# A change to a kernel

A Trainium2 kernel in raw Bass. Each change is traced through the code before it is run; then its result is given, and at the end why.

## The inputs

From the reference program:

~~~python
kernel_name = 'mk_cond_resid_d1_seqx_r2_0a40cd'
_drawn_inputs = setup_inputs
def setup_inputs(seed: int=0):
    np.random.seed(seed)
    _w = jnp.asarray
    def _rec_inputs():
        import jax
        import jax.numpy as jnp
        _rk = jax.random.key(seed)
        x = -0.000125 + 0.9999 * jax.random.normal(jax.random.fold_in(_rk, 1), (8, 512, 512), jnp.float32)
        _lenS = 512 - jax.random.randint(jax.random.fold_in(_rk, 7), (8,), 0, max(1, 512 // 4) + 1, jnp.int32)
        _lenS2 = 512 - jax.random.randint(jax.random.fold_in(_rk, 8), (8,), 0, max(1, 512 // 4) + 1, jnp.int32)
        cond_1024 = -0.00493535 + 1.00056 * jax.random.normal(jax.random.fold_in(_rk, 11), (8, 512), jnp.float32)
        return (x, cond_1024)
    x, cond_1024 = _rec_inputs()
    def _L0_cond_setup():
        import jax, jax.numpy as jnp
        import numpy as np
        INPUT_DIM = 512
        LATENT_DIM = 512
        key = jax.random.key(seed)
        ks = jax.random.split(key, 8)
        B, T = (64, 256)
        concat_dim = INPUT_DIM + LATENT_DIM
        s = lambda fan_in: 1.0 / np.sqrt(fan_in)
        return {'x': jax.random.normal(ks[0], (B, T, INPUT_DIM), dtype=jnp.float32), 'h0': jax.random.normal(ks[1], (B, LATENT_DIM), dtype=jnp.float32), 'w_W': jax.random.uniform(ks[2], (concat_dim, 2 * LATENT_DIM), jnp.float32, -s(concat_dim), s(concat_dim)), 'w_b': jax.random.uniform(ks[3], (2 * LATENT_DIM,), jnp.float32, -s(concat_dim), s(concat_dim)), 'wx_W': jax.random.uniform(ks[4], (INPUT_DIM, LATENT_DIM), jnp.float32, -s(INPUT_DIM), s(INPUT_DIM)), 'wx_b': jax.random.uniform(ks[5], (LATENT_DIM,), jnp.float32, -s(INPUT_DIM), s(INPUT_DIM)), 'wh_W': jax.random.uniform(ks[6], (LATENT_DIM, LATENT_DIM), jnp.float32, -s(LATENT_DIM), s(LATENT_DIM)), 'wh_b': jax.random.uniform(ks[7], (LATENT_DIM,), jnp.float32, -s(LATENT_DIM), s(LATENT_DIM))}
    _L0_cond_all = _L0_cond_setup()
    _L0_cond_in = {k: v for k, v in _L0_cond_all.items() if k in ('w_W', 'w_b', 'wx_W', 'wx_b', 'wh_W', 'wh_b')}
    del _L0_cond_all
    return {'x': x, 'cond_1024': cond_1024, 'L0_cond_w_W': _L0_cond_in['w_W'], 'L0_cond_w_b': _L0_cond_in['w_b'], 'L0_cond_wx_W': _L0_cond_in['wx_W'], 'L0_cond_wx_b': _L0_cond_in['wx_b'], 'L0_cond_wh_W': _L0_cond_in['wh_W'], 'L0_cond_wh_b': _L0_cond_in['wh_b']}
def setup_inputs(seed=0):
    import zlib
    import numpy as np
    out = dict(_drawn_inputs(seed))
    spreads = {}
    factors = {'L0_cond_w_b': 25.789, 'L0_cond_wx_b': 2.765, 'L0_cond_wh_b': 5.617}
    for name, (base, spread) in spreads.items():
        noise = np.random.default_rng([zlib.crc32(name.encode()), seed]).standard_normal(out[name].shape)
        drawn = base * np.exp(spread * noise) if base else spread * noise
        out[name] = jnp.asarray(drawn.astype(out[name].dtype))
    for name, factor in factors.items():
        out[name] = (out[name] * factor).astype(out[name].dtype)
    return out
~~~

## The kernel

This version passes the check below. Lines that stand in the diff are not repeated here, as marked.

~~~python
import concourse.bass as bass
from concourse import mybir
from contextlib import ExitStack
F32 = mybir.dt.float32
ALU = mybir.AluOpType
# ... lines 6 to 15 stand in the diff
    STEPS = 16
# ... lines 17 to 35 stand in the diff
    HALF = REGION + 2
    ctx = ExitStack()
    with ctx:
        def sb(name, shape, dt=F32):
            return ctx.enter_context(nc.sbuf_tensor(name, shape, dt))
        def sem(name):
            return ctx.enter_context(nc.semaphore(name))
# ... lines 43 to 108 stand in the diff
        def held(eng, value):
            return value if isinstance(value, int) else eng.snap(value)
        @block.sync
        def _(sp):
# ... lines 113 to 285 stand in the diff
                dve.wait_ge(z_ready[o], nxt)
# ... lines 287 to 369 stand in the diff
    from concourse.bass_utils import run_bass_kernel_spmd
    x, cond = np.asarray(x), np.asarray(cond_1024)
    w_W, wx_W, wh_W = np.asarray(L0_cond_w_W), np.asarray(L0_cond_wx_W), np.asarray(L0_cond_wh_W)
    w_b, wx_b, wh_b = np.asarray(L0_cond_w_b), np.asarray(L0_cond_wx_b), np.asarray(L0_cond_wh_b)
# ... lines 374 to 405 stand in the diff
    return np.ascontiguousarray(got.reshape(B, T, D))
~~~

## The check

Each version is built for the chip and then run in the instruction-level simulator with its race detector on. The run must end, and the outputs must be finite and agree with the reference within bounds. A version can fail by a data race, a semaphore race, a deadlock, NaN or inf, wrong values, a read of memory that it has not written, or a refusal by the build. The simulator fills memory that was never written with NaN and refuses most reads of bytes that still belong to an earlier tile.

## Change 1, to the kernel above

~~~diff
--- before.py
+++ after.py
@@ -6,10 +6,9 @@
 ACT = mybir.ActivationFunctionType
 P = 128
 Q = 32
-def build(nc, x, h0, w_h, w_x, b_x, b_h, out):
+def build(nc, x, h0, w_h, w_x, b_x, b_h, x_rows, out):
     KC, T, B = x.shape[1], x.shape[2], x.shape[3]
     GATES = 3
-    R, M, Z = range(GATES)
     HALVES = 2
     HC = KC // HALVES
     HB = HC * B
@@ -17,19 +16,22 @@
     RING = 4
     BLOCKS = T // STEPS
     TOK = STEPS * B
-    UNITS = HALVES * GATES * HC
-    S = STEPS - 1
     TILES = P // Q
-    COLS = GATES * P
-    x_list = [(u, k) for u in range(UNITS) for k in range(KC)]
-    X_EACH = len(x_list) // STEPS
-    X_UNITS = RING * X_EACH // KC
-    X_ENDS = [[u for u, k in x_list[X_EACH * s:X_EACH * (s + 1)] if k == KC - 1] for s in range(STEPS)]
-    RM_A = (0, P, 0)
-    RMZ_B = (P, P + P // 2, 1)
-    Z_A = (2 * P + P // 2, P // 2, 2)
-    GROUP_BANKS = 3
-    WX_PARTS = 6
+    GROUPS = T // RING
+    GT = RING * B
+    PER_BLOCK = STEPS // RING
+    SLOTS = 2
+    W = HC * Q
+    COLS = HALVES * GATES * W
+    RM_AT = [0, 4 * W]
+    Z_AT = [2 * W, 3 * W]
+    M_AT = [0, 5 * W]
+    M = [0, 1]
+    R = [1, 0]
+    RM_BANK = [0, 2]
+    Z_BANK = [1, 3]
+    X_BANK = 4
+    ROWS = Q // B
     PAIR = 2
     TRI = 3
     REGION = HB * TRI
@@ -43,66 +45,58 @@
         def halves(name):
             return [sem(f"{name}{o}") for o in range(HALVES)]
         x_sb = sb("x_sb", [P, KC, T * B])
-        x_next = sb("x_next", [P, RING, KC, TOK])
-        wx_step = sb("wx_step", [P, RING, X_EACH, P])
-        wx = sb("wx", [P, UNITS, KC, P])
+        x_grp = sb("x_grp", [P, KC, GT])
+        wx = sb("wx", [P, KC, TILES, COLS])
         wh = sb("wh", [P, KC, TILES, COLS])
-        bias_x = sb("bias_x", [P, UNITS])
-        bias_h = sb("bias_h", [P, KC])
-        xg = sb("xg", [P, 2, STEPS, UNITS, B])
+        bias_x = sb("bias_x", [P, COLS])
+        xs = sb("xs", [P, COLS])
+        xs_biased = sb("xs_biased", [P, COLS])
+        ahead = sb("ahead", [P, SLOTS, RING, COLS])
         h_0 = sb("h_0", [P, KC, B])
         h = sb("h", [P, RING, HALVES, HALF])
         y = sb("y", [P, 2, KC, STEPS, B])
-        turned = sb("turned", [P, HALVES, GATES, HC, Q])
-        add = sb("add", [P, 2, HALVES, GATES, HB, PAIR])
-        pre_r = sb("pre_r", [P, HALVES, HB])
-        pre_z = sb("pre_z", [P, HALVES, HB])
+        turned_rm = sb("turned_rm", [P, HALVES, ROWS // PAIR, 2, HB, PAIR])
+        turned_z = sb("turned_z", [P, HALVES, HC, Q])
         m_by = sb("m_by", [P, HALVES, HB, PAIR])
         m_pre = sb("m_pre", [P, HALVES, HB, PAIR])
         h_by = sb("h_by", [P, HALVES, HB, TRI])
         warm = sb("warm", [P, KC])
         ps = ctx.enter_context(nc.psum_tensor("ps", [P, 8, 512], F32))
-        X_BANK = 4
         def h_of(s, k):
             o, ci = divmod(k, HC)
             at = 1 + TRI * B * ci + 1
             return h[:, s % RING, o, at:at + TRI * (B - 1) + 1:TRI]
-        def product_of(o, g):
-            return turned[:, o, g, :, 0:B]
-        def x_of(par, o, g):
-            return add[:, par, o, g, :, 1].rearrange("p (c b) -> p c b", b=B)
-        bias_loaded = sem("bias_loaded")
-        h0_loaded = sem("h0_loaded")
-        wh_loaded = sem("wh_loaded")
-        wx_loaded = [sem(f"wx_loaded{i}") for i in range(WX_PARTS)]
         x0_loaded = sem("x0_loaded")
         x_loaded = sem("x_loaded")
-        x_next_loaded = [sem(f"x_next_loaded{r}") for r in range(RING)]
-        wx_step_loaded = [sem(f"wx_step_loaded{r}") for r in range(RING)]
+        x_grp_loaded = [sem(f"x_grp_loaded{k}") for k in range(KC)]
+        wx_loaded = [sem(f"wx_loaded{k}") for k in range(KC)]
+        wh_loaded = sem("wh_loaded")
+        bias_x_loaded = sem("bias_x_loaded")
+        bias_h_loaded = sem("bias_h_loaded")
+        h0_loaded = sem("h0_loaded")
         y_stored = sem("y_stored")
+        x_left = sem("x_left")
+        ahead_loaded = [sem(f"ahead_loaded{i}") for i in range(SLOTS)]
+        LANDED = 2 * TILES * 16
         start_h = sem("start_h")
-        ps_cleared = sem("ps_cleared")
         constants = sem("constants")
-        rm_a_done = sem("rm_a_done")
-        z_a_done = sem("z_a_done")
-        rmz_b_done = sem("rmz_b_done")
-        rm_a_turned = sem("rm_a_turned")
-        z_a_turned = sem("z_a_turned")
-        rm_b_turned = sem("rm_b_turned")
-        z_b_turned = sem("z_b_turned")
+        ahead_cleared = sem("ahead_cleared")
+        bits_set = sem("bits_set")
+        rm_done = halves("rm_done")
+        z_done = halves("z_done")
+        rm_turned = halves("rm_turned")
+        z_turned = halves("z_turned")
         x_product = sem("x_product")
-        x_used = [sem(f"x_used{r}") for r in range(RING - 1)]
-        r_summed = halves("r_summed")
-        z_summed = halves("z_summed")
+        x_used = [sem(f"x_used{k}") for k in range(KC - 1)]
+        x_taken = sem("x_taken")
+        x_biased = sem("x_biased")
+        rm_ahead = halves("rm_ahead")
+        z_ahead = halves("z_ahead")
         r_ready = halves("r_ready")
         z_ready = halves("z_ready")
         m_pre_ready = halves("m_pre_ready")
         tanh_ready = halves("tanh_ready")
         h_ready = halves("h_ready")
-        x_placed = sem("x_placed")
-        hm_ready = halves("hm_ready")
-        xg_ready = sem("xg_ready")
-        xg_turned = sem("xg_turned")
         y_added = sem("y_added")
         y_taken = sem("y_taken")
         block = ctx.enter_context(nc.Block())
@@ -113,173 +107,198 @@
             sp.sem_inc(y_stored, 2 * 16)
             x_flat = x.rearrange("p c t b -> p c (t b)")
             out_flat = out.rearrange("p c t b -> p c (t b)")
-            wx_flat = w_x.rearrange("p u k n -> p (u k) n")
+            def load_x_grp(k, cols):
+                sp.dma_start(x_grp[:, k], x_flat[:, k, cols]).then_inc(x_grp_loaded[k], 16)
+            def put_ahead(slot, turn):
+                sp.dma_start(x_rows, xs_biased[:, :]).then_inc(x_left, 16)
+                sp.wait_ge(x_left, turn)
+                of = x_rows.rearrange("(j t b) n -> j b t n", t=RING, b=B)
+                for j in range(TILES):
+                    at = Q * j
+                    sp.dma_start(ahead[at:at + B, slot, :, W:COLS - W], of[j, :, :, W:COLS - W])\
+                        .then_inc(ahead_loaded[slot], 16)
+                    sp.dma_start(ahead[at + B:at + 2 * B, slot], of[j]).then_inc(ahead_loaded[slot], 16)
             sp.dma_start(x_sb[:, :, 0:TOK], x_flat[:, :, 0:TOK]).then_inc(x0_loaded, 16)
-            for i in range(WX_PARTS):
-                us = slice(i * UNITS // WX_PARTS, (i + 1) * UNITS // WX_PARTS)
-                sp.dma_start(wx[:, us], w_x[:, us]).then_inc(wx_loaded[i], 16)
-                if i == 0:
-                    sp.dma_start(bias_x[:, :], b_x).then_inc(bias_loaded, 16)
-                    sp.dma_start(bias_h[:, :], b_h).then_inc(bias_loaded, 16)
-                    sp.dma_start(h_0[:, :, :], h0).then_inc(h0_loaded, 16)
+            for k in range(KC):
+                sp.dma_start(wx[:, k], w_x[:, k]).then_inc(wx_loaded[k], 16)
+            sp.dma_start(bias_x[:, :], b_x).then_inc(bias_x_loaded, 16)
+            sp.wait_ge(ahead_cleared, 1)
+            for j in range(TILES):
+                for o in range(HALVES):
+                    to = ahead[Q * j:Q * j + B].rearrange("p s t n -> p (s t) n")
+                    sp.dma_start(to[:, :, M_AT[o]:M_AT[o] + W], b_h[j, o]).then_inc(bias_h_loaded, 16)
+            sp.dma_start(h_0[:, :, :], h0).then_inc(h0_loaded, 16)
             for k in range(KC):
                 sp.dma_start(wh[:, k], w_h[:, k]).then_inc(wh_loaded, 16)
-            def load_wx(s):
-                sp.dma_start(wx_step[:, s % RING], wx_flat[:, s * X_EACH:(s + 1) * X_EACH])\
-                    .then_inc(wx_step_loaded[s % RING], 16)
-            for r in range(RING):
-                load_wx(r)
-                sp.dma_start(x_next[:, r], x_flat[:, :, TOK:2 * TOK]).then_inc(x_next_loaded[r], 16)
+            for k in range(KC):
+                load_x_grp(k, slice(2 * GT, 3 * GT))
             sp.dma_start(x_sb[:, :, TOK:2 * TOK], x_flat[:, :, TOK:2 * TOK]).then_inc(x_loaded, 16)
+            for g in range(2):
+                sp.wait_ge(x_biased, g + 1)
+                put_ahead(g, (g + 1) * 16)
             with sp.Fori(0, BLOCKS) as i:
-                after = sp.snap((i + 2) % BLOCKS)
-                cols = bass.ds(sp.snap(after * TOK), TOK)
+                cols = bass.ds(sp.snap((i + 2) % BLOCKS * TOK), TOK)
                 sp.wait_ge(x_loaded, sp.snap(i * 16 + 16))
                 sp.dma_start(x_sb[:, :, cols], x_flat[:, :, cols]).then_inc(x_loaded, 16)
-                for s in range(STEPS):
-                    if s % RING == 0:
-                        turn = sp.snap(i * (STEPS // RING) + (s // RING + 1))
-                    if s % RING < RING - 1:
-                        sp.wait_ge(x_used[s % RING], turn)
-                    else:
-                        sp.wait_ge(x_product, sp.snap(i * UNITS + (s // RING + 1) * X_UNITS + UNITS))
-                    load_wx((s + RING) % STEPS)
-                    if s >= STEPS - RING:
-                        sp.dma_start(x_next[:, s % RING], x_flat[:, :, cols]).then_inc(x_next_loaded[s % RING], 16)
+                for g in range(PER_BLOCK):
+                    turn = sp.snap(i * PER_BLOCK + (g + 1))
+                    grp_cols = bass.ds(sp.snap((i * PER_BLOCK + (g + 3)) % GROUPS * GT), GT)
+                    for k in range(KC):
+                        if k < KC - 1:
+                            sp.wait_ge(x_used[k], turn)
+                        else:
+                            sp.wait_ge(x_product, sp.snap(i * PER_BLOCK + (g + 3)))
+                        load_x_grp(k, grp_cols)
+                    sp.wait_ge(x_biased, sp.snap(i * PER_BLOCK + (g + 3)))
+                    put_ahead(g % SLOTS, sp.snap((i * PER_BLOCK + (g + 3)) * 16))
                 sp.wait_ge(y_added, sp.snap(i * STEPS + 2 * STEPS))
                 sp.sem_inc(y_taken, 1)
                 sp.dma_start(out_flat[:, :, bass.ds(sp.snap(i * TOK), TOK)],
                              y[:, bass.ds(sp.snap(i % 2), 1)].rearrange("p a c t b -> p (a c) (t b)"))\
                     .then_inc(y_stored, 16)
             sp.wait_ge(x_loaded, (BLOCKS + 1) * 16)
-            for r in range(RING):
-                sp.wait_ge(wx_step_loaded[r], (T // RING + 1) * 16)
-                sp.wait_ge(x_next_loaded[r], (BLOCKS + 1) * 16)
+            for k in range(KC):
+                sp.wait_ge(x_grp_loaded[k], (GROUPS + 1) * 16)
+            for slot in range(SLOTS):
+                sp.wait_ge(ahead_loaded[slot], (GROUPS // SLOTS + 1) * LANDED)
             sp.wait_ge(y_stored, 16 * (BLOCKS + 2))
         @block.tensor
         def _(pe):
-            def x_product_of(u, k, w, moving):
+            def x_products(k, stands):
                 for j in range(TILES):
-                    at = slice(Q * j, Q * (j + 1))
-                    mm = pe.matmul(ps[at, X_BANK + u % X_UNITS, 0:TOK], w[:, at], moving,
+                    mm = pe.matmul(ps[Q * j:Q * (j + 1), X_BANK, 0:COLS], stands, wx[:, k, j, :],
                                    start=(k == 0), stop=(k == KC - 1), tile_position=(0, Q * j))
-                if k == KC - 1:
-                    mm.then_inc(x_product, 1)
                 return mm
-            def first_x_products():
-                for u, k in x_list:
-                    if k == 0 and u >= X_UNITS:
-                        pe.wait_ge(xg_ready, u - X_UNITS + 1)
-                    if k == 0 and u * WX_PARTS % UNITS == 0:
-                        pe.wait_ge(wx_loaded[u * WX_PARTS // UNITS], 16)
-                    x_product_of(u, k, wx[:, u, k, :], x_sb[:, k, 0:TOK])
-            def x_products(i, s):
-                pe.wait_ge(wx_step_loaded[s], held(pe, i * 16 + 16))
-                pe.wait_ge(x_next_loaded[s], held(pe, (i // (STEPS // RING)) * 16 + 16))
-                for n in range(X_EACH):
-                    u, k = divmod(s * X_EACH + n, KC)
-                    if k == 0:
-                        pe.wait_ge(xg_ready, held(pe, i * X_UNITS + (UNITS - X_UNITS + u + 1)))
-                    last = x_product_of(u, k, wx_step[:, s, n, :], x_next[:, s, k, :])
-                if s < RING - 1:
-                    last.then_inc(x_used[s], 1)
-            def products(group, half, s):
-                at, cols, bank = group
+            def products(bank, at, cols, half, s):
                 for k in range(half * HC, (half + 1) * HC):
                     for j in range(TILES):
                         mm = pe.matmul(ps[Q * j:Q * j + B, bank, 0:cols], h_of(s - 1, k),
-                                       wh[:, k, j, at:at + cols], start=(k == 0), stop=(k == KC - 1),
-                                       tile_position=(0, Q * j))
+                                       wh[:, k, j, at:at + cols], start=False, stop=(k == KC - 1),
+                                       skip_group_check=True, tile_position=(0, Q * j))
                 return mm
-            def step(t0, s):
-                nxt = held(pe, t0 + (s + 1))
-                pe.wait_ge(h_ready[0], nxt)
-                products(RM_A, 0, s)
-                pe.wait_ge(z_b_turned, nxt)
-                products(RMZ_B, 0, s)
-                pe.wait_ge(h_ready[1], nxt)
-                products(RM_A, 1, s).then_inc(rm_a_done, 1)
-                products(Z_A, 0, s)
-                products(Z_A, 1, s).then_inc(z_a_done, 1)
-                products(RMZ_B, 1, s).then_inc(rmz_b_done, 1)
+            def rm(o, half, s):
+                return products(RM_BANK[o], RM_AT[o], 2 * W, half, s)
+            def z(o, half, s):
+                return products(Z_BANK[o], Z_AT[o], W, half, s)
+            pe.wait_ge(start_h, 1)
+            pe.wait_ge(wx_loaded[0], 16)
+            for o in range(HALVES):
+                for bank, cols in ((RM_BANK[o], 2 * W), (Z_BANK[o], W)):
+                    for j in range(TILES):
+                        mm = pe.matmul(ps[Q * j:Q * (j + 1), bank, 0:cols], h[:, 0, 0, 0:Q], wx[:, 0, j, 0:cols],
+                                       start=True, stop=True, tile_position=(0, Q * j))
+            mm.then_inc(bits_set, 1)
             pe.wait_ge(x0_loaded, 16)
-            first_x_products()
+            for g in range(2):
+                if g:
+                    pe.wait_ge(x_taken, g)
+                for k in range(KC):
+                    if g == 0 and k:
+                        pe.wait_ge(wx_loaded[k], 16)
+                    last = x_products(k, x_sb[:, k, GT * g:GT * (g + 1)])
+                last.then_inc(x_product, 1)
             pe.wait_ge(wh_loaded, KC * 16)
-            pe.wait_ge(ps_cleared, 1)
-            with nc.Fori(0, T // RING, engines=(mybir.EngineType.PE,), hint_back_edge=True) as i:
+            pe.wait_ge(z_ahead[1], 1)
+            with nc.Fori(0, GROUPS, engines=(mybir.EngineType.PE,), hint_back_edge=True) as i:
                 t0 = pe.snap(i * RING)
                 for s in range(RING):
-                    step(t0, s)
-                    x_products(i, s)
+                    nxt = held(pe, t0 + (s + 1))
+                    pe.wait_ge(h_ready[0], nxt)
+                    rm(0, 0, s)
+                    if s == 0:
+                        loaded = held(pe, i * 16 + 16)
+                    pe.wait_ge(z_ahead[0], nxt)
+                    rm(1, 0, s)
+                    if s == 0:
+                        taken = held(pe, i + 2)
+                    z(0, 0, s)
+                    pe.wait_ge(h_ready[1], nxt)
+                    rm(0, 1, s).then_inc(rm_done[0], 1)
+                    z(0, 1, s).then_inc(z_done[0], 1)
+                    rm(1, 1, s).then_inc(rm_done[1], 1)
+                    z(1, 0, s)
+                    z(1, 1, s).then_inc(z_done[1], 1)
+                    pe.wait_ge(x_grp_loaded[s], loaded)
+                    if s == 0:
+                        pe.wait_ge(x_taken, taken)
+                    last = x_products(s, x_grp[:, s, :])
+                    last.then_inc(x_used[s] if s < RING - 1 else x_product, 1)
         @block.scalar
         def _(act):
-            def empty(u, which, unit0):
-                act.wait_ge(bias_loaded, 2 * 16)
-                act.wait_ge(x_product, unit0 + (u + 1))
-                dst = xg[:, which, :, u, :].rearrange("p a t b -> p (a t) b")
-                act.activation(dst, ps[:, X_BANK + u % X_UNITS, 0:TOK].rearrange("p (t b) -> p t b", b=B),
-                               ACT.Identity, bias=bias_x[:, u:u + 1]).then_inc(xg_ready, 1)
-            def place_x(which, s):
-                dst = add[:, s % 2].rearrange("p o g i w -> p (o g i) w")[:, :, 1]
-                act.activation(dst, xg[:, which, s].rearrange("p a u b -> p (a u b)"), ACT.Copy).then_inc(x_placed, 1)
-            def reset(o, nxt):
-                act.wait_ge(r_summed[o], nxt)
-                act.activation(m_by[:, o, :, 1], pre_r[:, o, :], ACT.Sigmoid).then_inc(r_ready[o], 1)
-            def update(o, nxt):
-                act.wait_ge(z_summed[o], nxt)
-                act.activation(h_by[:, o, :, 2], pre_z[:, o, :], ACT.Sigmoid).then_inc(z_ready[o], 1)
-            def new(o, s, nxt):
-                act.wait_ge(m_pre_ready[o], nxt)
+            def put_rm(o, slot, t):
+                at = RM_AT[o]
+                act.activation(ps[:, RM_BANK[o], 0:2 * W], ahead[:, slot, t, at:at + 2 * W], ACT.Copy)\
+                    .then_inc(rm_ahead[o], 1)
+            def put_z(o, slot, t):
+                at = Z_AT[o]
+                act.activation(ps[:, Z_BANK[o], 0:W], ahead[:, slot, t, at:at + W], ACT.Copy).then_inc(z_ahead[o], 1)
+            def take_x():
+                return act.activation(xs[:, :], ps[:, X_BANK, 0:COLS], ACT.Copy).then_inc(x_taken, 1)
+            def reset(o):
+                act.activation(m_by[:, o, :, 1], turned_rm[:, o, 0, R[o], :, 0], ACT.Sigmoid).then_inc(r_ready[o], 1)
+            def update(o):
+                act.activation(h_by[:, o, :, 2].rearrange("p (c b) -> p c b", b=B), turned_z[:, o, :, 0:B], ACT.Sigmoid)\
+                    .then_inc(z_ready[o], 1)
+            def new(o, s):
                 n_twice = h[:, (s - 1) % RING, o, 1:1 + REGION].rearrange("p (i w) -> p i w", w=TRI)[:, :, 0::2]
                 act.activation(n_twice, m_pre[:, o, :, 1].unsqueeze(2).to_broadcast([P, HB, 2]), ACT.Tanh)\
                     .then_inc(tanh_ready[o], 1)
-            def step(t0, s, this, other, unit0):
+            def step(i, t0, s):
                 nxt = held(act, t0 + (s + 1))
-                reset(0, nxt)
-                update(0, nxt)
-                new(0, s, nxt)
-                reset(1, nxt)
-                update(1, nxt)
-                new(1, s, nxt)
-                for u in X_ENDS[s]:
-                    empty(u, other, unit0)
-                if s < S:
-                    place_x(this, s + 1)
-                else:
-                    act.wait_ge(xg_ready, unit0 + UNITS)
-                    act.sem_inc(xg_turned, 1)
-                    place_x(other, 0)
-            act.wait_ge(bias_loaded, 2 * 16)
-            act.activation(warm[:, :], bias_h[:, :], ACT.Sigmoid)
-            for u in range(UNITS):
-                empty(u, slice(0, 1), 0)
-            act.wait_ge(xg_ready, UNITS)
-            place_x(slice(0, 1), 0)
+                slot, t = (s + 1) // RING % SLOTS, (s + 1) % RING
+                if t == 0:
+                    turn = held(act, (i * (PER_BLOCK // SLOTS) + ((s + 1) // RING // SLOTS + 1)) * LANDED)
+                act.wait_ge(rm_turned[0], nxt)
+                reset(0)
+                if t == 0:
+                    act.wait_ge(ahead_loaded[slot], turn)
+                put_rm(0, slot, t)
+                act.wait_ge(z_turned[0], nxt)
+                update(0)
+                act.wait_ge(m_pre_ready[0], nxt)
+                new(0, s)
+                act.wait_ge(rm_turned[1], nxt)
+                put_rm(1, slot, t)
+                reset(1)
+                put_z(0, slot, t)
+                act.wait_ge(z_turned[1], nxt)
+                put_z(1, slot, t)
+                update(1)
+                act.wait_ge(m_pre_ready[1], nxt)
+                new(1, s)
+                if s % RING == RING - 1:
+                    act.wait_ge(x_product, held(act, i * PER_BLOCK + (s // RING + 3)))
+                    act.wait_ge(x_biased, held(act, i * PER_BLOCK + (s // RING + 2)))
+                    take_x()
+            act.wait_ge(h0_loaded, 16)
+            act.activation(warm[:, :], h_0[:, :, 0], ACT.Sigmoid)
+            for g in range(2):
+                act.wait_ge(x_product, g + 1)
+                if g:
+                    act.wait_ge(x_biased, g)
+                take_x()
+            act.wait_ge(bits_set, 1)
+            act.wait_ge(bias_h_loaded, HALVES * TILES * 16)
+            act.wait_ge(ahead_loaded[0], LANDED)
+            for o in range(HALVES):
+                put_rm(o, 0, 0)
+                put_z(o, 0, 0)
             with nc.Fori(0, BLOCKS, engines=(mybir.EngineType.Activation,), hint_back_edge=True) as i:
                 t0 = act.snap(i * STEPS)
-                this = bass.ds(act.snap(i % 2), 1)
-                other = bass.ds(act.snap((i + 1) % 2), 1)
-                unit0 = act.snap(i * UNITS + UNITS)
                 for s in range(STEPS):
-                    step(t0, s, this, other, unit0)
+                    step(i, t0, s)
         @block.vector
         def _(dve):
-            def turn(bank, at, o, g0, g1):
-                cols = (g1 - g0) * HC * Q
-                return dve.transpose(turned[:, o, g0:g1].rearrange("p g c q -> p (g c) q"),
-                                     ps[:, bank, at:at + cols].rearrange("p (c q) -> p c q", q=Q))
-            def sum_r(o, par, nxt):
-                dve.tensor_tensor(pre_r[:, o].rearrange("p (c b) -> p c b", b=B), product_of(o, R), x_of(par, o, R),
-                                  ALU.add).then_inc(r_summed[o], 1)
-            def sum_z(o, par, nxt):
-                dve.tensor_tensor(pre_z[:, o].rearrange("p (c b) -> p c b", b=B), product_of(o, Z), x_of(par, o, Z),
-                                  ALU.add).then_inc(z_summed[o], 1)
-            def mix_m(o, par, nxt):
+            def turn_rm(o):
+                return dve.transpose(turned_rm[:, o].rearrange("p r g (c b) w -> p (g c) r w b", b=B),
+                                     ps[:, RM_BANK[o], 0:2 * W].rearrange("p (c q) -> p c q", q=Q))
+            def turn_z(o):
+                return dve.transpose(turned_z[:, o], ps[:, Z_BANK[o], 0:W].rearrange("p (c q) -> p c q", q=Q))
+            def mix_m(o, nxt):
                 dve.wait_ge(r_ready[o], nxt)
-                dve.wait_ge(hm_ready[o], nxt)
                 dve.tensor_tensor_scan(m_pre[:, o].rearrange("p i w -> p (i w)"),
                                        m_by[:, o].rearrange("p i w -> p (i w)"),
-                                       add[:, par, o, M].rearrange("p i w -> p (i w)"), 0.0, ALU.mult, ALU.add)\
+                                       turned_rm[:, o, 0, M[o]].rearrange("p i w -> p (i w)"), 0.0, ALU.mult, ALU.add)\
                     .then_inc(m_pre_ready[o], 1)
             def mix_h(o, s, nxt):
                 dve.wait_ge(tanh_ready[o], nxt)
@@ -287,83 +306,74 @@
                 dve.tensor_tensor_scan(h[:, s % RING, o, 0:REGION], h_by[:, o].rearrange("p i w -> p (i w)"),
                                        h[:, (s - 1) % RING, o, 1:1 + REGION], 0.0, ALU.mult, ALU.add)\
                     .then_inc(h_ready[o], 1)
-            def step(t0, i, s):
+            def step(t0, s):
                 nxt = held(dve, t0 + (s + 1))
-                par = s % 2
+                dve.wait_ge(rm_done[0], nxt)
                 if s % RING == 0:
                     dve.wait_ge(y_added, held(dve, t0 + (s + STEPS)))
-                dve.wait_ge(rm_a_done, nxt)
-                turn(0, 0, 0, R, Z).then_inc(rm_a_turned, 1)
-                dve.wait_ge(rm_a_turned, nxt)
-                dve.wait_ge(x_placed, nxt)
-                sum_r(0, par, nxt)
-                dve.wait_ge(z_a_done, nxt)
-                turn(2, 0, 0, Z, GATES).then_inc(z_a_turned, 1)
-                dve.wait_ge(z_a_turned, nxt)
-                sum_z(0, par, nxt)
-                mix_m(0, par, nxt)
-                dve.wait_ge(rmz_b_done, nxt)
-                turn(1, 0, 1, R, Z).then_inc(rm_b_turned, 1)
+                turn_rm(0).then_inc(rm_turned[0], 1)
+                dve.wait_ge(z_done[0], nxt)
+                turn_z(0).then_inc(z_turned[0], 1)
+                mix_m(0, nxt)
+                dve.wait_ge(rm_done[1], nxt)
+                turn_rm(1).then_inc(rm_turned[1], 1)
                 mix_h(0, s, nxt)
-                dve.wait_ge(rm_b_turned, nxt)
-                sum_r(1, par, nxt)
-                turn(1, P, 1, Z, GATES).then_inc(z_b_turned, 1)
-                dve.wait_ge(z_b_turned, held(dve, t0 + (s + 2)))
-                sum_z(1, par, nxt)
-                mix_m(1, par, nxt)
+                dve.wait_ge(z_done[1], nxt)
+                turn_z(1).then_inc(z_turned[1], 1)
+                mix_m(1, nxt)
                 mix_h(1, s, nxt)
-            dve.sem_inc(z_b_turned, 1)
-            dve.memset(ps[:, 0:GROUP_BANKS, :], 0.0).then_inc(ps_cleared, 1)
+            dve.memset(h[:, :, :, :], 0.0).then_inc(start_h, 1)
             dve.memset(m_by[:, :, :, :], 0.0).then_inc(constants, 1)
             dve.memset(h_by[:, :, :, :], 0.0).then_inc(constants, 1)
-            dve.memset(h[:, :, :, :], 0.0).then_inc(start_h, 1)
             dve.wait_ge(constants, 2)
             dve.memset(h_by[:, :, :, 1], -1.0).then_inc(constants, 1)
             dve.wait_ge(constants, 3)
-            dve.wait_ge(ps_cleared, 1)
             dve.wait_ge(h0_loaded, 16)
             dve.wait_ge(start_h, 1)
+            dve.wait_ge(bits_set, 1)
             for o in range(HALVES):
                 for ci in range(HC):
-                    start = dve.tensor_copy(h_of(S, HC * o + ci), h_0[:, HC * o + ci, :])
+                    start = dve.tensor_copy(h_of(RING - 1, HC * o + ci), h_0[:, HC * o + ci, :])
                     start.then_inc(h_ready[o] if ci == HC - 1 else start_h, 1)
             dve.wait_ge(start_h, 1 + HALVES)
             with nc.Fori(0, BLOCKS, engines=(mybir.EngineType.DVE,), hint_back_edge=True) as i:
                 t0 = dve.snap(i * STEPS)
                 for s in range(STEPS):
-                    step(t0, i, s)
+                    step(t0, s)
         @block.gpsimd
         def _(pool):
-            def hidden(o, par, nxt):
-                pool.wait_ge(rm_b_turned if o else rm_a_turned, nxt)
-                pool.tensor_tensor(add[:, par, o, M, :, 0].rearrange("p (c b) -> p c b", b=B), product_of(o, M),
-                                   bias_h[:, HC * o:HC * (o + 1)].unsqueeze(2).to_broadcast([P, HC, B]), ALU.add)\
-                    .then_inc(hm_ready[o], 1)
+            def add_bias():
+                pool.tensor_tensor(xs_biased[:, :], xs[:, :], bias_x[:, :], ALU.add).then_inc(x_biased, 1)
             def add_x(s, t0, which, after):
                 if s == 0:
                     pool.wait_ge(y_stored, held(pool, t0 + 16))
+                pool.wait_ge(h_ready[1], after)
                 pool.wait_ge(h_ready[0], after)
-                pool.wait_ge(h_ready[1], after)
-                at = s * B
-                cols = slice(t0 * B + at, t0 * B + at + B) if isinstance(t0, int) else bass.ds(t0 * B + at, B)
+                xs_of = x_sb[:, :, bass.ds(t0 * B + B * s, B)].rearrange("p (o c) b -> p o c b", c=HC)
                 hs = h[:, s % RING, :, 1:1 + REGION].rearrange("p o (c b w) -> p o c b w", b=B, w=TRI)[:, :, :, :, 1]
                 pool.tensor_tensor(y[:, which, :, s, :].rearrange("p a (o c) b -> p (a o) c b", c=HC),
-                                   x_sb[:, :, cols].rearrange("p (o c) b -> p o c b", c=HC), hs, ALU.add)\
-                    .then_inc(y_added, 1)
-            def step(t0, s, which):
-                nxt = held(pool, t0 + (s + 1))
-                for o in range(HALVES):
-                    hidden(o, s % 2, nxt)
-                add_x(s, t0, which, held(pool, t0 + (s + 2)))
+                                   xs_of, hs, ALU.add).then_inc(y_added, 1)
             pool.sem_inc(y_added, STEPS)
-            pool.wait_ge(bias_loaded, 2 * 16)
+            pool.memset(ahead[:, :, :, :], 0.0).then_inc(ahead_cleared, 1)
+            pool.wait_ge(bias_x_loaded, 16)
             pool.wait_ge(x0_loaded, 16)
+            for g in range(2):
+                pool.wait_ge(x_taken, g + 1)
+                if g:
+                    pool.wait_ge(ahead_loaded[0], LANDED)
+                add_bias()
             with nc.Fori(0, BLOCKS, engines=(mybir.EngineType.Pool,), hint_back_edge=True) as i:
                 t0 = pool.snap(i * STEPS)
                 which = bass.ds(pool.snap(i % 2), 1)
                 pool.wait_ge(x_loaded, pool.snap(i * 16 + 16))
                 for s in range(STEPS):
-                    step(t0, s, which)
+                    add_x(s, t0, which, held(pool, t0 + (s + 2)))
+                    if s % RING == RING - 1:
+                        g = s // RING
+                        pool.wait_ge(x_taken, held(pool, i * PER_BLOCK + (g + 3)))
+                        pool.wait_ge(ahead_loaded[(g + 1) % SLOTS],
+                                     held(pool, (i * (PER_BLOCK // SLOTS) + ((g + 1) // SLOTS + 1)) * LANDED))
+                        add_bias()
 def kernel(x, cond_1024, L0_cond_w_W, L0_cond_w_b, L0_cond_wx_W, L0_cond_wx_b, L0_cond_wh_W, L0_cond_wh_b):
     import numpy as np
     import concourse.bacc as bacc
@@ -374,32 +384,37 @@
     B, T, D = x.shape
     KC = D // P
     J = P // Q
+    G = 4
     def by_partition(a, axis):
         a = np.moveaxis(a, axis, 0)
         a = a.reshape(J, KC, Q, *a.shape[1:]).swapaxes(1, 2)
         return a.reshape(P, KC, *a.shape[3:])
     def gates(rz, m):
-        return [rz[..., 0:D], m, rz[..., D:2 * D]]
+        return [m, rz[..., 0:D], rz[..., D:2 * D]]
+    def by_tile(a):
+        n = a.ndim - 2
+        a = a.reshape(*a.shape[:-1], J, 2, KC // 2, Q)
+        halves = (a[..., 0, :, :], np.flip(a, n)[..., 1, :, :])
+        a = np.stack(halves, n + 2)
+        a = a.transpose(*range(n), n + 1, n + 2, n, n + 3, n + 4)
+        return a.reshape(*a.shape[:n + 1], 3 * P)
     rows_h = by_partition(np.stack(gates(w_W[D:], wh_W), 1), 0)
     rows_x = by_partition(np.stack(gates(w_W[:D], wx_W), 1), 0)
-    to_h = rows_h.reshape(P, KC, 3, J, 2, KC // 2, Q).transpose(0, 1, 3, 2, 4, 5, 6)
-    rm_a, rmz_b = to_h[:, :, :, 0:2, 0], to_h[:, :, :, :, 1]
-    z_a = to_h[:, :, :, 2, 0]
-    h_cols = np.concatenate([a.reshape(P, KC, J, -1) for a in (rm_a, rmz_b, z_a)], 3)
+    b_x = by_tile(np.stack(gates(w_b, wx_b), 0))
+    b_h = wh_b.reshape(J, 2, KC // 2 * Q)
     arrays = {
         "x": np.ascontiguousarray(by_partition(x, 2).transpose(0, 1, 3, 2)),
         "h0": np.ascontiguousarray(by_partition(cond, 1)),
-        "w_h": np.ascontiguousarray(h_cols),
-        "w_x": np.ascontiguousarray(rows_x.reshape(P, KC, 3, J, 2, KC // 2, Q).transpose(0, 4, 2, 5, 1, 3, 6)
-                                    .reshape(P, 3 * KC, KC, P)),
-        "b_x": np.ascontiguousarray(by_partition(np.stack(gates(w_b, wx_b), 1), 0).reshape(P, 2, KC // 2, 3)
-                                    .transpose(0, 1, 3, 2).reshape(P, 3 * KC)),
-        "b_h": np.ascontiguousarray(by_partition(wh_b, 0)),
+        "w_h": np.ascontiguousarray(by_tile(rows_h)),
+        "w_x": np.ascontiguousarray(by_tile(rows_x)),
+        "b_x": np.ascontiguousarray(np.repeat(b_x, Q, 0)),
+        "b_h": np.ascontiguousarray(np.broadcast_to(b_h[:, :, None, None], (J, 2, B, 2 * G, KC // 2 * Q))),
     }
     nc = bacc.Bacc("TRN2", target_bir_lowering=False, num_devices=1)
     args = {n: nc.dram_tensor(f"in_{n}", a.shape, F32, kind="ExternalInput").ap() for n, a in arrays.items()}
     out = nc.dram_tensor("out_h", (P, KC, T, B), F32, kind="ExternalOutput").ap()
-    build(nc, out=out, **args)
+    x_rows = nc.dram_tensor("x_rows", (P, 3 * P), F32).ap()
+    build(nc, x_rows=x_rows, out=out, **args)
     r = run_bass_kernel_spmd(nc, [{f"in_{n}": a for n, a in arrays.items()}], core_ids=[0])
     got = r.results[0]["out_h"]
     got = got.reshape(J, Q, KC, T, B).transpose(4, 3, 0, 2, 1)
~~~

### Trace

1. The diff in order.
   - Constants: `GROUPS`=128, `GT`=32, `W`=64, `COLS`=384, `SLOTS`=2. `RM_AT`, `Z_AT` and `M_AT` give the columns; gates sit in PSUM banks 0-3 and x in bank 4.
   - Buffers: `x_grp`, `xs`, `xs_biased`, `ahead`, `turned_rm` and `turned_z` are new, and a DRAM scratch `x_rows` is added. `add`, `pre_r`, `pre_z` and `xg` go.
   - SP: group loads of x, and `put_ahead` through DRAM.
   - PE: seeding matmuls, then step matmuls with `start=False`.
   - ACT: writes seeds into PSUM and copies x out.
   - DVE: one transpose per half and kind, and no sums.
   - Pool: bias add and residual.
   - Host: `by_tile`, bias replication, `x_rows`.

2. Layout. `by_tile` gives 384 columns per j: half 0 is m, r, z at 0, 64, 128; half 1 is flipped, z, r, m at 192, 256, 320. `RM_AT`=[0,256], `Z_AT`=[128,192], `M_AT`=[0,320], `M`=[0,1] and `R`=[1,0] agree. `b_x` is (4,384) repeated 32 times, one row per output partition. `b_h[j,o]` is [8,8,64], and the target `to[:, :, M_AT[o]:...]` is [8 partitions, 8, 64]. Index d = 128j+32k+q matches `by_partition`.

3. What does a step compute? Rows 32j+0..7 receive r and z of x, plus the `b_h` columns for m. Rows +8..15 receive all x columns. The step matmul adds to rows 0..7 only. After the turn, q = (r w b): w=0 holds hm and w=1 holds xm, both at r=0. The scan over `m_by`=[0,r] with [hm,xm] yields r·hm+xm. That is right for the gate equations the old code had. Rows 16..31 are zeros from the pool memset.

4. Do the matmuls accumulate on ACT's seed? ACT writes do not alter written bits, as the Trainium skill's PSUM page says, and a matmul without start adds only where a bit is set. The seeding matmuls cover `ps[Q * j:Q * (j + 1), bank, 0:cols]` with `start=True`: 128 columns in banks 0 and 2, 64 in banks 1 and 3, every quadrant. No later start touches banks 0-3; `x_products` starts only in bank 4. Their operands are `h` after `start_h`≥1 and `wx[:,0]` after its load. ACT's first puts wait on `bits_set`.

5. `rm_ahead` is never waited on. Does PE read-modify bank 0 early? For step t, rm(0) follows `h_ready[0]`≥t+1, from `mix_h(0)` of t-1, which waits `tanh_ready[0]`, issued on ACT after `put_rm(0)`. Bank 2: in ACT's `step`, `put_rm(1)` precedes `put_z(0)`, and PE waits `z_ahead[0]`≥t+1 before `rm(1, 0, s)`. Bank 1 is covered by the same wait. Bank 3: `put_z(1)` precedes `new(1)`, which leads to `h_ready[1]`, waited before z(1). This leans on one engine's completions coming in order; ACT is strict FIFO by the skill. The unchanged initial copies also let `h_ready[o]` stand for the earlier ci=0 copy.

6. Can ACT seed before DVE has turned? put_rm(0) follows `rm_turned[0]`, put_z(0) follows `z_turned[0]`, and put_rm(1) and put_z(1) follow their own turns. Each turn waits the matching done count, incremented on the last matmul of its bank in the step. Counts are t+1 throughout. No two engines share a bank.

7. Bank 4 and `xs`. Start-up: product 1, take 1, PE waits `x_taken`≥1, product 2; take 2 also waits `x_biased`≥1. Loop group 0: PE waits `x_taken`≥2 and makes product 3; ACT waits product≥3 and biased≥2, then take 3. Group 127: waits taken 129, product 130. Bank and `xs` reuse are ordered.

8. DRAM `x_rows` and `xs_biased`. Put n writes `x_rows`, waits `x_left`≥16(n+1), then reads it with 8 DMAs totalling 128. Could put n+1 overwrite too soon? It needs `x_biased` n+2, and pool waits the previous put's landing first. At G=4i+g it waits slot (g+1)%2 at 2i+(g+1)//2+1 times 128, which is put G+1. For G=3: slot 0, 384, the third landing there, put 4. Right.

9. `ahead` slot reuse. Put G+2 overwrites group G, last read in step 4G+2. It waits `x_biased`≥G+3, behind take_x at the end of step 4G+3. ACT's read of the next group at s=15, i=0: slot 0, turn (0+2+1)·128=384, put 4. Right. Final SP wait: 65·128 for 130 puts.

10. `x_grp`: first load is group 2; PE group G waits 16(G+1) and SP reloads (G+3)%128 after `x_used[k]`≥G+1, or `x_product`≥G+3 for k=3. Total is 129 loads. Start-up products read x columns 0..63, inside the 128 loaded.

11. Deadlock? At group end SP waits `x_biased` G+3, which needs pool after step 4G+3, then take_x, then PE's product of group G. None needs the put being waited for: ACT's next seed, group G+1, came from the preceding put. The block-end `y_added` needs only finished steps. DVE's wait `t0+s+16` needs residuals before step s, which pool issues before its bias waits.

12. DVE hazards. `turned_rm` is rewritten only after `r_ready` and the scan; mix_m's wait on `r_ready` reaches `rm_turned` through ACT. `turned_z` is read by ACT and covered by `z_ready`. The `y_added` wait still guards the `h` ring.

13. Legality. The output of `turn_rm` is (g c) stride 16 count 4, r stride 64, w stride 1, b stride 2: four free dims, and g (32) merges with c (16·2). The skill describes a 4-D tensor layout. Input shape is [P,4,32] against output [P,4,2,2,8]; element counts match at 128, and no printed line rejects differing shapes. Pool touches no PSUM. SBUF is about 140 KiB.

14. Forecast: every count closes. The riskiest new access is ACT's seeding of PSUM under `start=False` matmuls, closed by `bits_set` and the chain through `z_ahead[0]` and `h_ready`. The remaining doubt is the builder's view of the five-entry transpose output. A pass is expected.

Verdict before the run: it passes the check (chance of passing: 77 in 100).

### Result

The version passed the check. It also gave the right result on a Trainium2 chip.

## Why change 1 passed

A near version failed with a data race:

~~~text
PsumBankConflict: PSUM bank conflict (core 0): Activation READ(ps) and the earlier PE WRITE(ps) both use PSUM bank 4, partitions 0-31, and nothing orders them: the earlier instruction is PE instruction #317 and engine Activation is only synchronized with PE instructions through #316.
Prior Instruction I-682 :  PE Matmult wait:S[x_grp_loaded3]>=R[PE_tmp_454] out=[dt.float32@ps_set+2048:[[4096, 32], [1, 384]]] in=[dt.float32@wx_set+4608:[[6144, 128], [1, 384]], dt.float32@x_grp_set+96:[[128, 128], [1, 32]]] start_tensor_calc=False stop_tensor_calc=True tile_size=(128, 32) tile_position=(0, 0) 
[cut]
~~~

From that version to this one:

~~~diff
--- before.py
+++ after.py
@@ -88,5 +88,5 @@
         z_turned = halves("z_turned")
         x_product = sem("x_product")
-        x_used = [sem(f"x_used{k}") for k in range(KC)]
+        x_used = [sem(f"x_used{k}") for k in range(KC - 1)]
         x_taken = sem("x_taken")
         x_biased = sem("x_biased")
@@ -145,5 +145,8 @@
                     grp_cols = bass.ds(sp.snap((i * PER_BLOCK + (g + 3)) % GROUPS * GT), GT)
                     for k in range(KC):
-                        sp.wait_ge(x_used[k], turn)
+                        if k < KC - 1:
+                            sp.wait_ge(x_used[k], turn)
+                        else:
+                            sp.wait_ge(x_product, sp.snap(i * PER_BLOCK + (g + 3)))
                         load_x_grp(k, grp_cols)
                     sp.wait_ge(x_biased, sp.snap(i * PER_BLOCK + (g + 3)))
@@ -220,7 +223,5 @@
                         pe.wait_ge(x_taken, taken)
                     last = x_products(s, x_grp[:, s, :])
-                    last.then_inc(x_used[s], 1)
-                    if s == RING - 1:
-                        pe.sem_inc(x_product, 1)
+                    last.then_inc(x_used[s] if s < RING - 1 else x_product, 1)
         @block.scalar
         def _(act):
~~~

The easiest place to break is the hand-over of PSUM bank 4 from PE to ACT. At the end of each group, `take_x()` reads `ps[:, X_BANK, 0:COLS]` after waiting for `x_product` to reach G+3. That wait is sound only if the increment means the matmuls have finished. Here the increment rides on the k=3, j=3 matmul: `last.then_inc(x_used[s] if s < RING - 1 else x_product, 1)`. Matmuls complete in program order, so it also covers j=0 to 2.

The near version put the completion increment on `x_used[3]`, on which ACT never waits, and raised `x_product` by a separate `pe.sem_inc(x_product, 1)`. The Trainium skill's PSUM page gives the rule: a sequencer-only increment waits for earlier instructions to be dispatched, not completed. The message agrees. The unordered PE write is to bank 4, partitions 0-31, at `x_grp_set+96` and `wx_set+4608`, which is k=3, j=0, and Activation is synchronized only through #316. The reader is likely `take_x`, the only Activation read of that bank.

In the other direction, `pe.wait_ge(x_taken, taken)` keeps the next group's `start=True` matmul behind the copy. For banks 0-3, the done counts ride on matmuls and, in the loop, the seeds precede `z_ahead[0]` or the tanh that leads to `h_ready`.

The trace in hindsight. The forecast was right. Steps 4 to 9 decided it with the seeding order and the group counts. Step 7 counted bank 4 correctly (product 3 for group 0, taken 129 for group 127) but never asked whether the `x_product` increment sits on the matmul, which is the point that separates the near version.

Step 5's "unchanged initial copies" is false: `h_of(S,` became `h_of(RING - 1,`, though 15 % 4 and 3 name the same ring slot. Step 6's "No two engines share a bank" is false as worded: PE, ACT and DVE all use banks 0-3, in turns ordered by semaphores.

The pass settles step 14's doubt about the transpose output: the build accepted it, and the values were right in the simulator and on the chip.

To carry over. When a change hands a PSUM bank from PE to another engine, check that the semaphore the reader waits on is incremented by the last producing matmul, a later matmul or a drain, and not by a separate `sem_inc` after it with no wait or drain between.
